# A change to a kernel

A Trainium2 kernel in Tile for eight cores. Each change is traced through the code before it is run; then its result is given, and at the end why.

## The reference

~~~python
import numpy as np
import jax
import jax.numpy as jnp
def _softmax(x, axis=-1):
    return jax.nn.softmax(x, axis=axis)
def _gelu(x):
    return jax.nn.gelu(x, approximate=True)
def _silu(x):
    return jax.nn.silu(x)
def _sigmoid(x):
    return jax.nn.sigmoid(x)
def _layernorm(x, axis=-1, eps=1e-05):
    m = jnp.mean(x, axis=axis, keepdims=True)
    v = jnp.var(x, axis=axis, keepdims=True)
    return (x - m) / jnp.sqrt(v + eps)
def _scatter_add(tgt, idx, src, axis=0):
    return tgt.at[idx].add(src)
def _segment_sum(src, seg, n):
    return jax.ops.segment_sum(src, seg, n)
kernel_name = 'mk_xattn_ffn_d1_seqx_r8_ecbbb5'
def setup_float32(seed: int=0):
    np.random.seed(seed)
    _w = jnp.asarray
    def _rec_inputs():
        import jax
        import jax.numpy as jnp
        _rk = jax.random.key(0)
        x = -0.000125 + 0.9999 * jax.random.normal(jax.random.fold_in(_rk, 1), (64, 128, 128), jnp.float32)
        _lenS = 128 - jax.random.randint(jax.random.fold_in(_rk, 7), (64,), 0, max(1, 128 // 4) + 1, jnp.int32)
        _lenS2 = 77 - jax.random.randint(jax.random.fold_in(_rk, 8), (64,), 0, max(1, 77 // 4) + 1, jnp.int32)
        _ctx_768P = jax.random.normal(jax.random.fold_in(_rk, 11), (64, 16, 96), jnp.float32)
        _ctx_768c = jax.random.dirichlet(jax.random.fold_in(_rk, 511), 0.3 * jnp.ones((16,), jnp.float32), (64, 77))
        _ctx_768t = jnp.einsum('bsk,bkd->bsd', _ctx_768c, _ctx_768P)
        _ctx_768t = _ctx_768t * jax.lax.rsqrt(jnp.mean(jnp.square(_ctx_768t)) + 1e-12) * 0.953939
        ctx_768 = 0.00272024 + 0.999456 * (_ctx_768t + 0.3 * jax.random.normal(jax.random.fold_in(_rk, 611), (64, 77, 96), jnp.float32))
        return (x, ctx_768)
    x, ctx_768 = _rec_inputs()
    def _L0_xattn_setup():
        import jax, jax.numpy as jnp
        import numpy as np
        HEADS = 16
        DIM_HEAD = 64
        SCALE = DIM_HEAD ** (-0.5)
        QUERY_DIM = 128
        CONTEXT_DIM = 96
        INNER_DIM = HEADS * DIM_HEAD
        key = jax.random.key(0)
        ks = jax.random.split(key, 7)
        B, Nq, Nk = (8, 512, 77)
        x = jax.random.normal(ks[0], (B, Nq, QUERY_DIM), dtype=jnp.float32)
        context = jax.random.normal(ks[1], (B, Nk, CONTEXT_DIM), dtype=jnp.float32)
        Wq = jax.random.normal(ks[2], (QUERY_DIM, INNER_DIM), dtype=jnp.float32) * QUERY_DIM ** (-0.5)
        Wk = jax.random.normal(ks[3], (CONTEXT_DIM, INNER_DIM), dtype=jnp.float32) * CONTEXT_DIM ** (-0.5)
        Wv = jax.random.normal(ks[4], (CONTEXT_DIM, INNER_DIM), dtype=jnp.float32) * CONTEXT_DIM ** (-0.5)
        Wo = jax.random.normal(ks[5], (INNER_DIM, QUERY_DIM), dtype=jnp.float32) * INNER_DIM ** (-0.5)
        bo = jnp.zeros((QUERY_DIM,), dtype=jnp.float32)
        return {'x': x, 'context': context, 'Wq': Wq, 'Wk': Wk, 'Wv': Wv, 'Wo': Wo, 'bo': bo}
    _L0_xattn_all = _L0_xattn_setup()
    _L0_xattn_in = {k: v for k, v in _L0_xattn_all.items() if k in ('Wq', 'Wk', 'Wv', 'Wo', 'bo')}
    del _L0_xattn_all
    def _L0_ffn_setup():
        import jax, jax.numpy as jnp
        import numpy as np
        HIDDEN = 128
        INNER = 512
        def _weight_quant(w):
            scale = 1.0 / jnp.clip(jnp.mean(jnp.abs(w)), 1e-05)
            wq = jnp.clip(jnp.round(w * scale), -1.0, 1.0) / scale
            return w + jax.lax.stop_gradient(wq - w)
        def _act_quant(x):
            scale = 127.0 / jnp.clip(jnp.max(jnp.abs(x), axis=-1, keepdims=True), 1e-05)
            xq = jnp.clip(jnp.round(x * scale), -128.0, 127.0) / scale
            return x + jax.lax.stop_gradient(xq - x)
        def _bitlinear(x, w):
            return jnp.einsum('bsi,oi->bso', _act_quant(x), _weight_quant(w))
        key = jax.random.key(0)
        k0, k1, k2, k3 = jax.random.split(key, 4)
        x = jax.random.normal(k0, (4, 256, HIDDEN), dtype=jnp.float32)
        w_gate = jax.random.normal(k1, (INNER, HIDDEN), dtype=jnp.float32) / np.sqrt(HIDDEN)
        w_up = jax.random.normal(k2, (INNER, HIDDEN), dtype=jnp.float32) / np.sqrt(HIDDEN)
        w_down = jax.random.normal(k3, (HIDDEN, INNER), dtype=jnp.float32) / np.sqrt(INNER)
        return {'x': x, 'w_gate': w_gate, 'w_up': w_up, 'w_down': w_down}
    _L0_ffn_all = _L0_ffn_setup()
    _L0_ffn_in = {k: v for k, v in _L0_ffn_all.items() if k in ('w_gate', 'w_up', 'w_down')}
    del _L0_ffn_all
    return {'x': x, 'ctx_768': ctx_768, 'L0_xattn_Wq': _L0_xattn_in['Wq'], 'L0_xattn_Wk': _L0_xattn_in['Wk'], 'L0_xattn_Wv': _L0_xattn_in['Wv'], 'L0_xattn_Wo': _L0_xattn_in['Wo'], 'L0_xattn_bo': _L0_xattn_in['bo'], 'L0_ffn_w_gate': _L0_ffn_in['w_gate'], 'L0_ffn_w_up': _L0_ffn_in['w_up'], 'L0_ffn_w_down': _L0_ffn_in['w_down']}
def reference_float32(x, ctx_768, L0_xattn_Wq, L0_xattn_Wk, L0_xattn_Wv, L0_xattn_Wo, L0_xattn_bo, L0_ffn_w_gate, L0_ffn_w_up, L0_ffn_w_down):
    import jax
    import jax.numpy as jnp
    def _L0_xattn_ref(x, context, Wq, Wk, Wv, Wo, bo):
        import jax, jax.numpy as jnp
        import numpy as np
        HEADS = 16
        DIM_HEAD = 64
        SCALE = DIM_HEAD ** (-0.5)
        QUERY_DIM = 128
        CONTEXT_DIM = 96
        INNER_DIM = HEADS * DIM_HEAD
        B, Nq, _ = x.shape
        Nk = context.shape[1]
        q = x @ Wq
        k = context @ Wk
        v = context @ Wv
        q = q.reshape(B, Nq, HEADS, DIM_HEAD).transpose(0, 2, 1, 3)
        k = k.reshape(B, Nk, HEADS, DIM_HEAD).transpose(0, 2, 1, 3)
        v = v.reshape(B, Nk, HEADS, DIM_HEAD).transpose(0, 2, 1, 3)
        sim = jnp.einsum('bhid,bhjd->bhij', q, k) * SCALE
        attn = jax.nn.softmax(sim, axis=-1)
        out = jnp.einsum('bhij,bhjd->bhid', attn, v)
        out = out.transpose(0, 2, 1, 3).reshape(B, Nq, INNER_DIM)
        return out @ Wo + bo
    def _L0_ffn_ref(x, w_gate, w_up, w_down):
        import jax, jax.numpy as jnp
        import numpy as np
        HIDDEN = 128
        INNER = 512
        def _weight_quant(w):
            scale = 1.0 / jnp.clip(jnp.mean(jnp.abs(w)), 1e-05)
            wq = jnp.clip(jnp.round(w * scale), -1.0, 1.0) / scale
            return w + jax.lax.stop_gradient(wq - w)
        def _act_quant(x):
            scale = 127.0 / jnp.clip(jnp.max(jnp.abs(x), axis=-1, keepdims=True), 1e-05)
            xq = jnp.clip(jnp.round(x * scale), -128.0, 127.0) / scale
            return x + jax.lax.stop_gradient(xq - x)
        def _bitlinear(x, w):
            return jnp.einsum('bsi,oi->bso', _act_quant(x), _weight_quant(w))
        gate = jax.nn.silu(_bitlinear(x, w_gate))
        up = _bitlinear(x, w_up)
        return _bitlinear(gate * up, w_down)
    x = x + _L0_xattn_ref(_layernorm(x, axis=-1), ctx_768, L0_xattn_Wq, L0_xattn_Wk, L0_xattn_Wv, L0_xattn_Wo, L0_xattn_bo)
    x = x + _L0_ffn_ref(_layernorm(x, axis=-1), L0_ffn_w_gate, L0_ffn_w_up, L0_ffn_w_down)
    return x
_drawn_inputs = setup_float32
def setup_float32(seed=0):
    import zlib
    import numpy as np
    out = dict(_drawn_inputs(seed))
    spreads = {'L0_xattn_bo': (0.0, 0.1)}
    factors = {}
    for name, (base, spread) in spreads.items():
        noise = np.random.default_rng([zlib.crc32(name.encode()), seed]).standard_normal(out[name].shape)
        drawn = base * np.exp(spread * noise) if base else spread * noise
        out[name] = jnp.asarray(drawn.astype(out[name].dtype))
    for name, factor in factors.items():
        out[name] = (out[name] * factor).astype(out[name].dtype)
    return out
def setup_inputs():
    return {k: jnp.asarray(v).astype(jnp.bfloat16) for k, v in setup_float32(0).items()}
def reference(**inputs):
    out = reference_float32(**{k: v.astype(jnp.float32) for k, v in inputs.items()})
    return jax.tree.map(lambda v: v.astype(jnp.bfloat16), out)
~~~

## The kernel

This version passes the check below.

~~~python
import concourse.bass as bass
import concourse.replica_groups as rg
from concourse import mybir
from concourse.masks import make_identity
BF = mybir.dt.bfloat16
F16 = mybir.dt.float16
F32 = mybir.dt.float32
I32 = mybir.dt.int32
ALU = mybir.AluOpType
ACTF = mybir.ActivationFunctionType
AX = mybir.AxisListType
ET = mybir.EngineType
ALL = ("core_a", "core_b", "hbm")
G = 4
NK = 77
LIMIT = 1e25
RND = 1536.0
def input_shard_spec():
    return {"x": (ALL, None, None), "ctx_768": (ALL, None, None)}
def peer(arm, logical):
    node = arm.node_id_4
    dst = rg.logical_to_physical_core_id(logical % 128, node)
    a = rg.CoreAddress.from_physical(dst)
    return a.pnc, a.rid, rg.get_dma_mask_from_physical(arm.pa.phys, dst)
def arrivals(arm):
    base, node = arm.logical - arm.logical % 8, arm.node_id_4
    me = rg.logical_to_physical_core_id(base % 128, node)
    return sum(
        rg.get_dma_mask_from_physical(rg.logical_to_physical_core_id((base + r) % 128, node), me).bit_count()
        for r in range(1, 8)
    )
def kernel(tc, ins, outs):
    nc = tc.nc
    out = outs[0]
    V, A, P, T, S = nc.vector, nc.scalar, nc.gpsimd, nc.tensor, nc.sync
    from contextlib import ExitStack
    with ExitStack() as es:
        cst = es.enter_context(tc.sbuf_pool(name="cst", bufs=1))
        wk = es.enter_context(tc.sbuf_pool(name="wk", bufs=3))
        ps = es.enter_context(tc.psum_pool(name="ps", bufs=2))
        recv = [cst.tile([128, 7, 256], BF, name=f"recv{g}") for g in range(G)]
        x_sb = cst.tile([128, G, 2, 128], BF, name="x_sb")
        ctx_sb = cst.tile([128, 5, 96], BF, name="ctx_sb")
        wq_sb = cst.tile([128, 1024], BF, name="wq_sb")
        wk_sb = cst.tile([128, 1024], BF, name="wk_sb")
        wv_sb = cst.tile([128, 1024], BF, name="wv_sb")
        wo_sb = cst.tile([128, 8, 128], BF, name="wo_sb")
        bo_sb = cst.tile([128, 128], BF, name="bo_sb")
        wf_sb = cst.tile([128, 3, 512], BF, name="wf_sb")
        x_v = ins["x"].rearrange("(g b) t d -> g (b t) d", g=G).rearrange("g (p j) d -> p g j d", j=2)
        c_v = ins["ctx_768"].rearrange("b k c -> (b k) c")
        S.dma_start(out=x_sb[:, 0:1], in_=x_v[:, 0:1])
        A.dma_start(out=ctx_sb[:, 0:4], in_=c_v[0:512].rearrange("(c p) d -> p c d", p=128))
        A.dma_start(out=ctx_sb[0:104, 4], in_=c_v[512:616])
        S.dma_start(out=wk_sb[0:96], in_=ins["L0_xattn_Wk"][:, :])
        S.dma_start(out=x_sb[:, 1:G], in_=x_v[:, 1:G])
        S.dma_start(out=wq_sb[:], in_=ins["L0_xattn_Wq"][:, :])
        A.dma_start(out=wv_sb[0:96], in_=ins["L0_xattn_Wv"][:, :])
        S.dma_start(out=wo_sb[:], in_=ins["L0_xattn_Wo"].rearrange("(c p) o -> p c o", p=128))
        S.dma_start(out=bo_sb[:], in_=ins["L0_xattn_bo"].rearrange("(o d) -> o d", o=1).to_broadcast([128, 128]))
        S.dma_start(out=wf_sb[:, 0], in_=ins["L0_ffn_w_gate"].rearrange("(p c) d -> p (c d)", c=4))
        S.dma_start(out=wf_sb[:, 1], in_=ins["L0_ffn_w_up"].rearrange("(p c) d -> p (c d)", c=4))
        S.dma_start(out=wf_sb[:, 2], in_=ins["L0_ffn_w_down"][:, :])
        idb = cst.tile([128, 128], BF, name="idb")
        make_identity(nc, idb[:])
        idh = cst.tile([128, 128], F16, name="idh")
        one0 = cst.tile([128, 128], BF, name="one0")
        V.memset(one0[:], 1.0)
        onef = cst.tile([128, 128], F32, name="onef")
        P.memset(onef[:], 1.0)
        avg = cst.tile([128, 128], BF, name="avg")
        V.memset(avg[:], 1.0 / 128)
        mhalf = cst.tile([128, G, 2], F32, name="mhalf")
        V.memset(mhalf[:], -0.5)
        wake = cst.tile([128, 1], F32, name="wake")
        A.activation(wake[:], one0[:, 0:1], ACTF.Exp)
        xnT = cst.tile([128, G, 256], BF, name="xnT")
        ctxT = cst.tile([128, 616], BF, name="ctxT")
        V.memset(wk_sb[96:128], 0.0)
        V.memset(wv_sb[96:128], 0.0)
        V.memset(ctxT[96:128], 0.0)
        QT = cst.tile([128, G, 8, 256], BF, name="QT")
        KT = cst.tile([128, G, 8, 154], BF, name="KT")
        VV = cst.tile([128, 8, 16, 66], BF, name="VV")
        V.memset(VV[64:128, 0:2], 0.0)
        ptb = [cst.tile([128, 2, 4, 128], BF, name=f"ptb{i}") for i in range(3)]
        V.memset(ptb[0][64:128], 0.0)
        P.memset(ptb[1][64:128], 0.0)
        P.memset(VV[0:NK, 0:2, :, 64:65], 1.0)
        P.tensor_copy(idh[:], idb[:])
        den = cst.tile([128, 8, 2, 2, 4], F32, name="den")
        x1 = cst.tile([128, G, 2, 128], F32, name="x1")
        wgu = cst.tile([128, 2, 512], BF, name="wgu")
        wd = cst.tile([128, 4, 128], BF, name="wd")
        xo = cst.tile([128, G, 256], BF, name="xo")
        ot = cst.tile([128, G, 8, 2, 2, 64], BF, name="ot")
        mv1 = cst.tile([128, G, 2, 2], F32, name="mv1")
        rs1 = cst.tile([128, G, 2], F32, name="rs1")
        nb1 = cst.tile([128, G, 2], F32, name="nb1")
        def evac(eng, dst, src):
            if eng is A:
                A.copy(dst, src)
            else:
                V.tensor_copy(dst, src)
        def stats(dst, src, nm):
            st = wk.tile([128, 2, 6], F32, name=f"st_{nm}", tag="st")
            for j in range(2):
                V.bn_stats(st[:, j], src[:, j])
            for j in range(2):
                V.bn_aggr(dst[:, j], st[:, j])
        st1 = cst.tile([128, G, 2, 6], F32, name="st1")
        def ln1_stats(g):
            for j in range(2):
                V.bn_stats(st1[:, g, j], x_sb[:, g, j])
            for j in range(2):
                V.bn_aggr(mv1[:, g, j], st1[:, g, j])
        def ln1_rstd(gs):
            V.tensor_scalar(rs1[:, gs], mv1[:, gs, :, 1], 1e-5, None, ALU.add)
            P.tensor_tensor(rs1[:, gs], rs1[:, gs], mhalf[:, gs], ALU.pow)
        def ln1_shift(gs):
            V.scalar_tensor_tensor(nb1[:, gs], mv1[:, gs, :, 0], -1.0, rs1[:, gs], ALU.mult, ALU.mult)
        xns = {}
        def ln1_apply(g, eng):
            xn = wk.tile([128, 2, 128], BF, name=f"xn{g}", tag="xn")
            for j in range(2):
                eng.tensor_scalar(xn[:, j], x_sb[:, g, j], rs1[:, g, j:j + 1], nb1[:, g, j:j + 1], ALU.mult, ALU.add)
            xns[g] = xn
        def ln1_t(g):
            xn = xns.pop(g)
            pt = ps.tile([128, 2, 128], BF, name=f"xt{g}", tag="sm", bufs=3)
            for j in range(2):
                T.transpose(pt[:, j], xn[:, j], idb[:])
            V.tensor_copy(xnT[:, g], pt[:].rearrange("p j t -> p (j t)"))
        def ctx_t():
            pt = ps.tile([96, 616], BF, name="ctxT_ps", tag="sm", bufs=3)
            for c in range(5):
                n = 128 if c < 4 else 104
                T.transpose(pt[:, c * 128:c * 128 + n], ctx_sb[0:n, c], idb[0:n, 0:n])
            A.copy(ctxT[0:96], pt[:])
        def qt(g, c, eng):
            pq = ps.tile([128, 2, 256], F32, name=f"q{g}{c}", tag="sm", bufs=3)
            for i in range(2):
                T.matmul(pq[:, i], wq_sb[:, bass.ts(2 * c + i, 128)], xnT[:, g], start=True, stop=True)
            evac(eng, QT[:, g, 2 * c:2 * c + 2], pq[:])
        def kt(g, c, eng):
            n = 3 if c < 2 else 2
            pk = ps.tile([128, 3, 154], F32, name=f"k{g}{c}", tag="sm", bufs=3)
            for i in range(n):
                T.matmul(pk[:, i], wk_sb[:, bass.ts(3 * c + i, 128)], ctxT[:, g * 154:(g + 1) * 154], start=True, stop=True)
            evac(eng, KT[:, g, 3 * c:3 * c + n], pk[:, 0:n])
        def vv(b, i, eng):
            pv = ps.tile([NK, 512], F32, name=f"v{b}{i}", tag="sm", bufs=3)
            T.matmul(pv[:], ctxT[:, b * NK:(b + 1) * NK], wv_sb[:, bass.ts(i, 512)], start=True, stop=True)
            evac(eng, VV[0:NK, b, 8 * i:8 * i + 8, 0:64], pv[:].rearrange("k (h d) -> k h d", d=64))
        pts, ons, pTs = {}, {}, {}
        sps, oks = {}, {}
        def scores(n):
            b, c = divmod(n, 2)
            g, hb = divmod(b, 2)
            sp = [ps.tile([NK, 4, 128], F32, name=f"s{n}{s}", tag="s", bufs=3) for s in range(2)]
            for i in range(4):
                for s in range(2):
                    pr = 4 * c + i
                    rows = slice(64 * s, 64 * s + 64)
                    T.matmul(
                        sp[s][:, i].rearrange("k (j p) -> k j p", j=2),
                        KT[rows, g, pr, hb * NK:(hb + 1) * NK],
                        QT[rows, g, pr].rearrange("d (j h p) -> d j h p", j=2, h=2)[:, :, hb],
                        start=True, stop=True,
                    )
            sps[n] = sp
        def expo(n, s):
            A.activation(ptb[n % 3][0:NK, s], sps[n][s][:], ACTF.Exp, scale=0.125)
        def heads_mm(n, s):
            b, c = divmod(n, 2)
            pt = ptb[n % 3]
            o = ps.tile([128, 4, 65], F32, name=f"o{n}{s}", tag="o", bufs=2)
            for i in range(4):
                T.matmul(o[:, i], pt[:, s, i], VV[:, b, 2 * (4 * c + i) + s, 0:65], start=True, stop=True)
            V.reciprocal(den[:, b, c, s], o[:, :, 64])
            oks[n, s] = o
        def heads_norm(n, s, eng=V):
            b, c = divmod(n, 2)
            o = oks.pop((n, s))
            if c == 0 and s == 0:
                ons[b] = wk.tile([128, 2, 4, 2, 64], BF, name=f"on{b}", tag="on")
            if eng is A:
                for i in range(4):
                    A.mul(ons[b][:, c, i, s], o[:, i, 0:64], den[:, b, c, s, i:i + 1])
            else:
                src = o[:, :, 0:64]
                if eng is P:
                    raw = wk.tile([128, 4, 64], F32, name=f"raw{n}{s}", tag="raw")
                    A.copy(raw[:], src)
                    src = raw[:]
                eng.tensor_tensor(
                    ons[b][:, c, :, s], src,
                    den[:, b, c, s].unsqueeze(2).to_broadcast([128, 4, 64]), ALU.mult,
                )
            if c == 1 and s == 1:
                g, hb = divmod(b, 2)
                ob = ons.pop(b)
                for j in range(2):
                    S.dma_start_transpose(
                        out=ot[:, g, :, j, hb],
                        in_=ob[64 * j:64 * j + 64].rearrange("p c i s d -> p (c i s d)"),
                    )
        xb = cst.tile([128, 2, 2, 128], F32, name="xb")
        def bias(g):
            for j in range(2):
                P.tensor_tensor(xb[:, g, j], x_sb[:, g, j], bo_sb[:], ALU.add)
        ys = {}
        def wo_mm(g, j):
            if j == 0:
                ys[g] = ps.tile([128, 2, 128], F32, name=f"y{g}", tag="sm", bufs=3)
            if g >= 2:
                T.matmul(ys[g][:, j], idb[:], x_sb[:, g, j], start=True, stop=False)
                T.matmul(ys[g][:, j], avg[:], bo_sb[:], start=False, stop=False)
            for pr in range(8):
                T.matmul(ys[g][:, j], ot[:, g, pr, j].rearrange("p h t -> p (h t)"), wo_sb[:, pr], start=pr == 0 and g < 2, stop=pr == 7)
        def wo_add(g):
            if g < 2:
                V.tensor_tensor(x1[:, g], ys[g][:], xb[:, g], ALU.add)
            else:
                A.copy(x1[:, g], ys[g][:])
        asum = cst.tile([128, 3], F32, name="asum")
        wm = cst.tile([128, 4], F32, name="wm")
        wr = cst.tile([128, 3], F32, name="wr")
        wc = cst.tile([128, 4], F32, name="wc")
        t1s = []
        def ternary_sum(w):
            V.tensor_reduce(asum[:, w:w + 1], wf_sb[:, w], AX.X, ALU.add, apply_absolute_value=True)
        def ternary_mean():
            msum = ps.tile([128, 3], F32, name="msum", tag="sm", bufs=3)
            T.matmul(msum[:], onef[:], asum[:], start=True, stop=True)
            V.tensor_scalar(wm[:, 0:3], msum[:], 1.0 / 65536, 1e-5, ALU.mult, ALU.max)
        def ternary_mean2():
            V.reciprocal(wr[:], wm[:, 0:3])
            P.tensor_tensor(wm[:, 3:4], wm[:, 1:2], wm[:, 2:3], ALU.mult)
            P.tensor_scalar(wc[:, 0:4], wm[:, 0:4], 1.0 / 127, 0.0, ALU.mult, ALU.add)
            P.tensor_scalar(wc[:, 1:2], wr[:, 1:2], 1e-5, 0.0, ALU.mult, ALU.add)
            for w in range(3):
                t1 = wk.tile([128, 512], F16, name=f"t1{w}", tag="t1")
                P.tensor_scalar(t1[:], wf_sb[:, w], wr[:, w:w + 1], RND, ALU.mult, ALU.add)
                t1s.append(t1)
        def ternary_clip(w):
            V.tensor_scalar(t1s[w][:], t1s[w][:], RND + 1.0, RND - 1.0, ALU.min, ALU.max)
        def ternary_b(w):
            t1 = t1s[w]
            pw = ps.tile([128, 4, 128], F16, name=f"pw{w}", tag="sm", bufs=3)
            for c in range(4):
                src = t1[:, bass.ts(c, 128)] if w < 2 else t1[:].rearrange("o (p c) -> o c p", c=4)[:, c]
                T.transpose(pw[:, c], src, idh[:])
            dst = wgu[:, w] if w < 2 else wd[:].rearrange("p c o -> p (c o)")
            A.activation(dst, pw[:].rearrange("p c o -> p (c o)"), ACTF.Copy, bias=-RND)
        hqs, dhs = {}, {}
        mv2 = cst.tile([128, G, 2, 2], F32, name="mv2")
        st2 = cst.tile([128, G, 2, 6], F32, name="st2")
        rs2 = cst.tile([128, G, 2], F32, name="rs2")
        c2 = cst.tile([128, G, 2, 128], F32, name="c2")
        am2 = cst.tile([128, G, 2], F32, name="am2")
        ri2 = cst.tile([128, G, 2], F32, name="ri2")
        f2 = cst.tile([128, G, 2], F32, name="f2")
        dq2 = cst.tile([128, G, 3, 2], F32, name="dq2")
        q2 = cst.tile([128, 8, 128], F16, name="q2")
        qT2 = cst.tile([128, 8, 128], BF, name="qT2")
        sg2 = cst.tile([128, 3, 512], F32, name="sg2")
        h2 = cst.tile([128, 3, 512], F32, name="h2")
        ah2 = cst.tile([128, 8], F32, name="ah2")
        def ln2(g):
            def stat():
                for j in range(2):
                    V.bn_stats(st2[:, g, j], x1[:, g, j] if g < 2 else ys[g][:, j])
            def aggr():
                for j in range(2):
                    V.bn_aggr(mv2[:, g, j], st2[:, g, j])
            def eps():
                V.tensor_scalar(rs2[:, g], mv2[:, g, :, 1], 1e-5, None, ALU.add)
                for j in range(2):
                    P.tensor_scalar(c2[:, g, j], x1[:, g, j], -1.0, mv2[:, g, j, 0:1], ALU.mult, ALU.add)
                P.tensor_tensor(rs2[:, g], rs2[:, g], mhalf[:, g], ALU.pow)
            def amax():
                V.tensor_reduce(am2[:, g], c2[:, g], AX.X, ALU.max, apply_absolute_value=True)
            def scale():
                V.tensor_tensor(am2[:, g], am2[:, g], rs2[:, g], ALU.mult)
            def floor():
                V.tensor_scalar(am2[:, g], am2[:, g], 1e-5, None, ALU.max)
            def recip():
                V.reciprocal(ri2[:, g], am2[:, g])
            def factor():
                V.scalar_tensor_tensor(f2[:, g], ri2[:, g], -127.0, rs2[:, g], ALU.mult, ALU.mult)
                P.tensor_tensor(
                    dq2[:, g, 0:2], am2[:, g].unsqueeze(1).to_broadcast([128, 2, 2]),
                    wc[:, 0:4:3].unsqueeze(2).to_broadcast([128, 2, 2]), ALU.mult,
                )
                P.tensor_tensor(dq2[:, g, 2], ri2[:, g], wc[:, 1:2].to_broadcast([128, 2]), ALU.mult)
            return [stat, aggr, eps, amax, scale, floor, recip, factor]
        qTs, pus, sgs, hTs = {}, {}, {}, {}
        def quant_x(t):
            g, j = divmod(t, 2)
            P.tensor_scalar(q2[:, t], c2[:, g, j], f2[:, g, j:j + 1], RND, ALU.mult, ALU.add)
        def codes_t(t, eng=A):
            pq = ps.tile([128, 128], F16, name=f"pq{t}", tag="sm", bufs=3)
            T.transpose(pq[:], q2[:, t], idh[:])
            if eng is A:
                A.activation(qT2[:, t], pq[:], ACTF.Copy, bias=-RND)
            else:
                V.tensor_scalar(qT2[:, t], pq[:], -RND, None, ALU.add)
        def gate_up(t, again=False):
            g, j = divmod(t, 2)
            nm, tag, bufs = (f"{t}r", "sm", 3) if again else (f"{t}", "s", 3)
            pg = ps.tile([128, 512], F32, name=f"pg{nm}", tag=tag, bufs=bufs)
            T.matmul(pg[:], qT2[:, t], wgu[:, 0], start=True, stop=True)
            if t not in pus:
                pus[t] = ps.tile([128, 512], F32, name=f"pu{nm}", tag=tag, bufs=bufs)
            T.matmul(pus[t][:], qT2[:, t], wgu[:, 1], start=True, stop=True)
            A.activation(sg2[:, t % 3], pg[:], ACTF.Silu, scale=dq2[:, g, 0, j:j + 1])
        ths = {}
        def hid_mul(t):
            V.tensor_tensor(h2[:, t % 3], sg2[:, t % 3], pus.pop(t)[:], ALU.mult)
        def hid_max(t):
            V.tensor_reduce(ah2[:, t:t + 1], h2[:, t % 3], AX.X, ALU.max, apply_absolute_value=True)
        def hid_floor(t):
            g, j = divmod(t, 2)
            th = wk.tile([128, 1], F32, name=f"th{t}", tag="th")
            V.tensor_scalar(th[:], ah2[:, t:t + 1], 1.0 / 127, dq2[:, g, 2, j:j + 1], ALU.mult, ALU.max)
            ths[t] = th
        def hid_q(t, eng):
            g, j = divmod(t, 2)
            th = ths.pop(t)
            fh = wk.tile([128, 1], F32, name=f"fh{t}", tag="fh")
            V.reciprocal(fh[:], th[:])
            hq = wk.tile([128, 512], F16, name=f"hq{t}", tag="hq")
            eng.tensor_scalar(hq[:], h2[:, t % 3], fh[:], RND, ALU.mult, ALU.add)
            dh = wk.tile([128, 1], F32, name=f"dh{t}", tag="dh", bufs=4)
            P.tensor_tensor(dh[:], th[:], dq2[:, g, 1, j:j + 1], ALU.mult)
            hqs[t], dhs[t] = hq, dh
        def hidden_t(t):
            hq = hqs.pop(t)
            parts = 1 if t < 7 else 2
            hTs[t] = []
            for i in range(parts):
                n = 4 // parts
                ph = ps.tile([128, n, 128], F16, name=f"ph{t}{i}", tag="sm", bufs=3)
                for k in range(n):
                    T.transpose(ph[:, k], hq[:, bass.ts(i * n + k, 128)], idh[:])
                hT = wk.tile([128, n, 128], BF, name=f"hT{t}{i}", tag=f"hTs{parts}")
                if i == 0:
                    A.activation(hT[:], ph[:], ACTF.Copy, bias=-RND)
                else:
                    V.tensor_scalar(hT[:], ph[:], -RND, None, ALU.add)
                hTs[t] += [hT[:, k] for k in range(n)]
        pys = {}
        def down(t):
            hT = hTs.pop(t)
            py = ps.tile([128, 128], F32, name=f"py{t}", tag="o", bufs=2)
            for k in range(4):
                T.matmul(py[:], hT[k], wd[:, k], start=k == 0, stop=k == 3)
            pys[t] = py
        def result(t):
            g, j = divmod(t, 2)
            if t < 6:
                yo = wk.tile([128, 128], F32, name=f"yo{t}", tag="yo")
                A.mul(yo[:], pys.pop(t)[:], dhs.pop(t)[:])
                P.tensor_tensor(xo[:, g, bass.ts(j, 128)], yo[:], x1[:, g, j], ALU.add)
            else:
                V.scalar_tensor_tensor(xo[:, g, bass.ts(j, 128)], pys.pop(t)[:], dhs.pop(t)[:], x1[:, g, j], ALU.mult, ALU.add)
        gd = cst.tile([128, 4], F32, name="gd")
        gi = cst.tile([1, 1], I32, name="gi")
        def guard_part(i):
            part = den[:, 0:7] if i == 0 else den[:, 7:8]
            V.tensor_reduce(gd[:, i:i + 1], part, AX.XYZW, ALU.max)
            V.tensor_reduce(gd[:, 2 + i:3 + i], part, AX.XYZW, ALU.min)
        def guard_flags():
            V.tensor_scalar(gd[:, 0:2], gd[:, 0:2], LIMIT, None, ALU.is_le)
            V.tensor_scalar(gd[:, 2:4], gd[:, 2:4], 1.0 / LIMIT, None, ALU.is_ge)
        def guard_sum():
            pg = ps.tile([1, 1], F32, name="guard", tag="o", bufs=2)
            for i in range(4):
                T.matmul(pg[:], onef[:, 0:1], gd[:, i:i + 1], start=i == 0, stop=i == 3)
            return pg
        def guard_load():
            return nc.values_load(gi[:], engines=[ET.PE, ET.Activation, ET.DVE, ET.Pool, ET.SP], min_val=0, max_val=512)
        def safe_heads():
            with tc.For_i(0, G) as g:
                with tc.For_i(0, 8) as pr:
                    qz = wk.tile([128, 256], BF, name="qz", tag="qz")
                    V.tensor_copy(qz[:], QT[:, bass.ds(g, 1), bass.ds(pr, 1)].rearrange("d a b t -> d (a b t)"))
                    kz = wk.tile([128, 2, 154], BF, name="kz", tag="kz")
                    V.memset(kz[:], 0.0)
                    for s in range(2):
                        rows = slice(64 * s, 64 * s + 64)
                        V.tensor_copy(kz[rows, s], KT[rows, bass.ds(g, 1), bass.ds(pr, 1)].rearrange("d a b k -> d (a b k)"))
                    for j in range(2):
                        for hb in range(2):
                            nm = f"{j}{hb}"
                            pe = wk.tile([64, 2, NK], BF, name=f"gp{nm}", tag="gp")
                            mx = wk.tile([64, 3, 2], F32, name=f"gm{nm}", tag="gm")
                            for s in range(2):
                                sp = ps.tile([64, NK], F32, name=f"gs{nm}{s}", tag="sm", bufs=3)
                                T.matmul(sp[:], qz[:, 128 * j + 64 * hb:128 * j + 64 * hb + 64], kz[:, s, hb * NK:(hb + 1) * NK], start=True, stop=True)
                                V.tensor_reduce(mx[:, 0, s:s + 1], sp[:], AX.X, ALU.max)
                                V.tensor_scalar(mx[:, 0, s:s + 1], mx[:, 0, s:s + 1], -0.125, None, ALU.mult)
                                A.activation(pe[:, s], sp[:], ACTF.Exp, scale=0.125, bias=mx[:, 0, s:s + 1])
                            V.tensor_reduce(mx[:, 1], pe[:], AX.X, ALU.add)
                            V.reciprocal(mx[:, 2], mx[:, 1])
                            pq = ps.tile([NK, 2, 64], BF, name=f"gt{nm}", tag="sm", bufs=3)
                            for s in range(2):
                                T.transpose(pq[:, s], pe[:, s], idb[0:64, 0:64])
                            pt = wk.tile([NK, 2, 64], BF, name=f"gq{nm}", tag="gq")
                            V.tensor_copy(pt[:], pq[:])
                            o = ps.tile([64, 2, 64], F32, name=f"go{nm}", tag="o", bufs=2)
                            for s in range(2):
                                vh = VV[0:NK, bass.ds(2 * g + hb, 1), bass.ds(2 * pr + s, 1), 0:64].rearrange("k a b e -> k (a b e)")
                                T.matmul(o[:, s], pt[:, s], vh, start=True, stop=True)
                            on = wk.tile([64, 2, 64], BF, name=f"gn{nm}", tag="gn")
                            for s in range(2):
                                V.tensor_scalar(on[:, s], o[:, s], mx[:, 2, s:s + 1], None, ALU.mult)
                            po = ps.tile([128, 64], BF, name=f"gr{nm}", tag="sm", bufs=3)
                            T.transpose(po[:], on[:].rearrange("t s e -> t (s e)"), idb[0:64, 0:64])
                            V.tensor_copy(ot[:, bass.ds(g, 1), bass.ds(pr, 1), j, hb].rearrange("d a b t -> d (a b t)"), po[:])
        warm = ps.tile([128, 8, 128], BF, name="warm", tag="sm", bufs=3)
        for i in range(24):
            T.transpose(warm[:, i % 8], idb[:], idb[:])
        es.enter_context(tc.manual_schedule(engines={ET.PE, ET.Activation, ET.DVE, ET.Pool}))
        def spin(k):
            w = ps.tile([128, 128], BF, name="spin", tag="o", bufs=2)
            for _ in range(k):
                T.transpose(w[:], idb[:], idb[:])
        nop = lambda: None
        ln1_stats(0)
        ln1_rstd(slice(0, 1))
        ln1_stats(1)
        ctx_t()
        spin(7)
        kt(0, 0, A)
        kt(0, 1, A)
        kt(0, 2, A)
        spin(3)
        ln1_shift(slice(0, 1))
        ln1_apply(0, V)
        ln1_t(0)
        vv(0, 0, A)
        spin(3)
        ln1_stats(2)
        qt(0, 0, V)
        qt(0, 1, A)
        qt(0, 2, V)
        scores(0)
        expo(0, 0)
        qt(0, 3, A)
        expo(0, 1)
        ln1_stats(3)
        ln1_rstd(slice(1, G))
        vv(0, 1, V)
        ln1_shift(slice(1, G))
        ln1_apply(1, P)
        P.memset(ptb[2][64:128], 0.0)
        ln1_apply(2, P)
        ln1_apply(3, P)
        for b in range(2, 8):
            P.memset(VV[64:128, b], 0.0)
            P.memset(VV[0:NK, b, :, 64:65], 1.0)
            if b == 3:
                bias(1)
        units = [[] for n in range(16)]
        units[0] = [lambda: vv(1, 0, A), lambda: vv(1, 1, V)]
        for g in range(1, G):
            units[4 * g - 4] += [lambda g=g: (ln1_t(g), kt(g, 0, A))]
            units[4 * g - 3] += [lambda g=g: kt(g, 1, A), lambda g=g: qt(g, 0, V), lambda g=g: qt(g, 1, A)]
            units[4 * g - 2] += [lambda g=g: kt(g, 2, A), lambda g=g: qt(g, 2, V), lambda g=g: qt(g, 3, A)]
            units[4 * g - 1] += [lambda g=g: vv(2 * g, 0, A), lambda g=g: vv(2 * g, 1, V), nop]
            units[4 * g] += [lambda g=g: vv(2 * g + 1, 0, A), lambda g=g: vv(2 * g + 1, 1, V)]
        units[12] += [lambda: ternary_b(0)]
        units[13] += [nop, lambda: ternary_b(1), nop]
        units[14] += [nop, lambda: wo_mm(2, 0), lambda: wo_mm(2, 1)]
        units[15] += [nop, nop, nop]
        later = [(2, lambda: ternary_sum(0)), (3, lambda: ternary_sum(1)), (4, lambda: ternary_sum(2))]
        bias(0)
        for g in range(G - 1):
            if g < 2:
                later += [(4 * g + 6, lambda g=g: wo_mm(g, 0)), (4 * g + 6, lambda g=g: wo_mm(g, 1))]
                later += [(4 * g + 6, lambda g=g: wo_add(g))]
            if g == 0:
                later += [(6, ternary_mean), (6, ternary_mean2)]
            if g < 2:
                later += [(4 * g + 6, f) for f in ln2(g)]
            if g == 0:
                later += [(9, lambda w=w: ternary_clip(w)) for w in range(3)]
            if g == 1:
                later += [(12, lambda: quant_x(0)), (12, lambda: quant_x(1)), (13, lambda: quant_x(2)), (13, lambda: quant_x(3))]
        def slot(n):
            if later and later[0][0] <= n:
                later.pop(0)[1]()
        for n in range(15):
            u = units[n]
            scores(n + 1)
            expo(n + 1, 0)
            u[0]()
            heads_mm(n, 0)
            slot(n)
            expo(n + 1, 1)
            u[1]()
            heads_norm(n, 0)
            slot(n)
            heads_mm(n, 1)
            slot(n)
            u[2]()
            heads_norm(n, 1)
            slot(n)
        while later:
            slot(15)
        A.activation(wake[:], wake[:], ACTF.Silu)
        heads_mm(15, 0)
        codes_t(0, V)
        codes_t(1, V)
        heads_norm(15, 0)
        heads_mm(15, 1)
        wo_add(2)
        norm2 = ln2(2)
        norm2[0]()
        guard_part(1)
        gate_up(0)
        heads_norm(15, 1, P)
        norm2[1]()
        norm2[2]()
        guard_part(0)
        guard_flags()
        codes_t(2)
        codes_t(3)
        gate_up(1)
        pg = guard_sum()
        hid_mul(0)
        V.tensor_copy(gi[:], pg[:])
        ternary_b(2)
        hid_max(0)
        norm2[3]()
        norm2[4]()
        gate_up(2)
        hid_mul(1)
        norm2[5]()
        norm2[6]()
        norm2[7]()
        ok = guard_load()
        with tc.If(ok < 512, preferred_fallthrough_block=False):
            safe_heads()
            for g in range(G - 1):
                wo_mm(g, 0)
                wo_mm(g, 1)
                wo_add(g)
                for f in ln2(g):
                    f()
            for t in range(4):
                quant_x(t)
            for t in range(4):
                codes_t(t)
            for t in range(3):
                gate_up(t, True)
                if t < 2:
                    hid_mul(t)
                if t == 0:
                    hid_max(t)
        quant_x(4)
        quant_x(5)
        o_v = out.rearrange("(r g b) t d -> g r (b t) d", r=8, g=G).rearrange("g r (p j) d -> g p r (j d)", j=2)
        late = [lambda: wo_add(3)] + ln2(3) + [lambda: (quant_x(6), quant_x(7))]
        spots = {1: 4, 2: 5, 3: 1}
        def ffn_step(t):
            n = spots.get(t, 0)
            def step():
                nonlocal n
                if n > 0:
                    late.pop(0)()
                    n -= 1
            if 1 <= t < 6:
                gate_up(t + 2)
            if 1 <= t < 8:
                hid_max(t)
            step()
            if t == 0:
                step()
                step()
            if 1 <= t < 7:
                hid_mul(t + 1)
            step()
            if t < 8:
                hid_floor(t)
            step()
            if 3 <= t < 8:
                result(t - 3)
            if t < 8:
                hid_q(t, V if t == 7 else P)
            while n > 0:
                step()
            if 1 <= t < 9:
                hidden_t(t - 1)
            if t >= 2:
                down(t - 2)
            if t == 8:
                result(5)
            if t == 9:
                result(6)
                result(7)
            if t == 0:
                codes_t(4)
                wo_mm(3, 0)
                wo_mm(3, 1)
            if t == 1:
                codes_t(5)
            if t == 3:
                codes_t(6)
                codes_t(7)
        for t in range(2):
            ffn_step(t)
        with tc.collective(replica_groups=[list(range(8))], shared_outs=[r[:] for r in recv], sems=G) as cc:
            def send(g):
                for arm in tc.SwitchCoreId([ET.Pool, ET.SP]):
                    rank = arm.logical % 8
                    if rank == 0:
                        S.dma_start(out=o_v[g, :, 0], in_=xo[:, g])
                        cc.wait_entry_barrier(synchronizes=[recv[g][:]])
                        cc.wait_inc(cc.sems[g], arrivals(arm), acquire=[recv[g][:]])
                        S.dma_start(out=o_v[g, :, 1:8], in_=recv[g][:])
                    else:
                        pnc, rid, mask = peer(arm, arm.logical - rank)
                        cc.remote_dma(recv[g][:, rank - 1], xo[:, g], remote_sem=cc.sems[g],
                                      pid=pnc, routing_id=rid, dma_engine_mask=mask)
            for t in range(2, 10):
                ffn_step(t)
                if t >= 4 and t % 2 == 0:
                    send((t - 4) // 2)
            send(3)
~~~

## The check

Each version is built for the chip and then run in the instruction-level simulator with its race detector on. The run must end, and the outputs must be finite and agree with the reference within bounds. A version can fail by a data race, a semaphore race, a deadlock, NaN or inf, wrong values, a read of memory that it has not written, or a refusal by the build. The simulator fills memory that was never written with NaN and refuses most reads of bytes that still belong to an earlier tile. Tile gives a tile its slot at its first write; tiles of one tag take their slots in the order in which the code first writes them, while other ready work may be reordered; a deadlock over slots is found when the kernel is built.

## Change 1, to the kernel above

~~~diff
--- before.py
+++ after.py
@@ -188,16 +188,11 @@
                 for i in range(4):
                     A.mul(ons[b][:, c, i, s], o[:, i, 0:64], den[:, b, c, s, i:i + 1])
             else:
-                src = o[:, :, 0:64]
-                if eng is P:
-                    raw = wk.tile([128, 4, 64], F32, name=f"raw{n}{s}", tag="raw")
-                    A.copy(raw[:], src)
-                    src = raw[:]
                 eng.tensor_tensor(
-                    ons[b][:, c, :, s], src,
+                    ons[b][:, c, :, s], o[:, :, 0:64],
                     den[:, b, c, s].unsqueeze(2).to_broadcast([128, 4, 64]), ALU.mult,
                 )
-            if c == 1 and s == 1:
+            if c == 1 and s == 1 and b < 7:
                 g, hb = divmod(b, 2)
                 ob = ons.pop(b)
                 for j in range(2):
@@ -205,6 +200,11 @@
                         out=ot[:, g, :, j, hb],
                         in_=ob[64 * j:64 * j + 64].rearrange("p c i s d -> p (c i s d)"),
                     )
+        def last_t(c):
+            pt = ps.tile([128, 4, 128], BF, name=f"ot_ps{c}", tag="sm", bufs=3)
+            for i in range(4):
+                T.transpose(pt[:, i], ons[7][:, c, i].rearrange("p s d -> p (s d)"), idb[:])
+            A.copy(ot[:, 3, 4 * c:4 * c + 4, :, 1], pt[:].rearrange("p i (j t) -> p i j t", j=2))
         xb = cst.tile([128, 2, 2, 128], F32, name="xb")
         def bias(g):
             for j in range(2):
@@ -267,34 +267,42 @@
         sg2 = cst.tile([128, 3, 512], F32, name="sg2")
         h2 = cst.tile([128, 3, 512], F32, name="h2")
         ah2 = cst.tile([128, 8], F32, name="ah2")
-        def ln2(g):
+        def ln2_stats(g):
             def stat():
                 for j in range(2):
-                    V.bn_stats(st2[:, g, j], x1[:, g, j] if g < 2 else ys[g][:, j])
+                    V.bn_stats(st2[:, g, j], x1[:, g, j])
             def aggr():
                 for j in range(2):
                     V.bn_aggr(mv2[:, g, j], st2[:, g, j])
-            def eps():
-                V.tensor_scalar(rs2[:, g], mv2[:, g, :, 1], 1e-5, None, ALU.add)
+            def centre():
                 for j in range(2):
                     P.tensor_scalar(c2[:, g, j], x1[:, g, j], -1.0, mv2[:, g, j, 0:1], ALU.mult, ALU.add)
-                P.tensor_tensor(rs2[:, g], rs2[:, g], mhalf[:, g], ALU.pow)
+            return [stat, aggr, centre]
+        def ln2_scales(g0, g1):
+            gs, n = slice(g0, g1), g1 - g0
+            def eps():
+                V.tensor_scalar(rs2[:, gs], mv2[:, gs, :, 1], 1e-5, None, ALU.add)
+                P.tensor_tensor(rs2[:, gs], rs2[:, gs], mhalf[:, gs], ALU.pow)
             def amax():
-                V.tensor_reduce(am2[:, g], c2[:, g], AX.X, ALU.max, apply_absolute_value=True)
+                V.tensor_reduce(am2[:, gs], c2[:, gs], AX.X, ALU.max, apply_absolute_value=True)
             def scale():
-                V.tensor_tensor(am2[:, g], am2[:, g], rs2[:, g], ALU.mult)
+                V.tensor_tensor(am2[:, gs], am2[:, gs], rs2[:, gs], ALU.mult)
             def floor():
-                V.tensor_scalar(am2[:, g], am2[:, g], 1e-5, None, ALU.max)
+                V.tensor_scalar(am2[:, gs], am2[:, gs], 1e-5, None, ALU.max)
             def recip():
-                V.reciprocal(ri2[:, g], am2[:, g])
+                V.reciprocal(ri2[:, gs], am2[:, gs])
             def factor():
-                V.scalar_tensor_tensor(f2[:, g], ri2[:, g], -127.0, rs2[:, g], ALU.mult, ALU.mult)
-                P.tensor_tensor(
-                    dq2[:, g, 0:2], am2[:, g].unsqueeze(1).to_broadcast([128, 2, 2]),
-                    wc[:, 0:4:3].unsqueeze(2).to_broadcast([128, 2, 2]), ALU.mult,
-                )
-                P.tensor_tensor(dq2[:, g, 2], ri2[:, g], wc[:, 1:2].to_broadcast([128, 2]), ALU.mult)
-            return [stat, aggr, eps, amax, scale, floor, recip, factor]
+                V.scalar_tensor_tensor(f2[:, gs], ri2[:, gs], -127.0, rs2[:, gs], ALU.mult, ALU.mult)
+                for g in range(g0, g1):
+                    P.tensor_tensor(
+                        dq2[:, g, 0:2], am2[:, g].unsqueeze(1).to_broadcast([128, 2, 2]),
+                        wc[:, 0:4:3].unsqueeze(2).to_broadcast([128, 2, 2]), ALU.mult,
+                    )
+                    P.tensor_tensor(dq2[:, g, 2], ri2[:, g], wc[:, 1:2].to_broadcast([128, 2]), ALU.mult)
+            return [eps, amax, scale, floor, recip, factor]
+        def ln2(g):
+            st, sc = ln2_stats(g), ln2_scales(g, g + 1)
+            return [*st, *sc]
         qTs, pus, sgs, hTs = {}, {}, {}, {}
         def quant_x(t):
             g, j = divmod(t, 2)
@@ -514,33 +522,26 @@
         heads_mm(15, 0)
         codes_t(0, V)
         codes_t(1, V)
+        wo_add(2)
+        heads_mm(15, 1)
+        gate_up(0)
         heads_norm(15, 0)
-        heads_mm(15, 1)
-        wo_add(2)
-        norm2 = ln2(2)
-        norm2[0]()
         guard_part(1)
-        gate_up(0)
-        heads_norm(15, 1, P)
-        norm2[1]()
-        norm2[2]()
+        heads_norm(15, 1)
         guard_part(0)
         guard_flags()
+        last_t(0)
         codes_t(2)
         codes_t(3)
         gate_up(1)
         pg = guard_sum()
         hid_mul(0)
         V.tensor_copy(gi[:], pg[:])
-        ternary_b(2)
         hid_max(0)
-        norm2[3]()
-        norm2[4]()
+        last_t(1)
         gate_up(2)
         hid_mul(1)
-        norm2[5]()
-        norm2[6]()
-        norm2[7]()
+        ternary_b(2)
         ok = guard_load()
         with tc.If(ok < 512, preferred_fallthrough_block=False):
             safe_heads()
@@ -548,7 +549,7 @@
                 wo_mm(g, 0)
                 wo_mm(g, 1)
                 wo_add(g)
-                for f in ln2(g):
+                for f in ln2(g) if g < 2 else []:
                     f()
             for t in range(4):
                 quant_x(t)
@@ -560,11 +561,9 @@
                     hid_mul(t)
                 if t == 0:
                     hid_max(t)
-        quant_x(4)
-        quant_x(5)
         o_v = out.rearrange("(r g b) t d -> g r (b t) d", r=8, g=G).rearrange("g r (p j) d -> g p r (j d)", j=2)
-        late = [lambda: wo_add(3)] + ln2(3) + [lambda: (quant_x(6), quant_x(7))]
-        spots = {1: 4, 2: 5, 3: 1}
+        late = ln2_stats(2) + ln2_stats(3) + ln2_scales(2, 4) + [lambda: [quant_x(t) for t in range(4, 8)]]
+        spots = {0: 5, 1: 8}
         def ffn_step(t):
             n = spots.get(t, 0)
             def step():
@@ -574,6 +573,10 @@
                     n -= 1
             if 1 <= t < 6:
                 gate_up(t + 2)
+            if t == 0:
+                wo_mm(3, 0)
+                wo_mm(3, 1)
+                wo_add(3)
             if 1 <= t < 8:
                 hid_max(t)
             step()
@@ -601,11 +604,9 @@
             if t == 9:
                 result(6)
                 result(7)
-            if t == 0:
+            if t == 1:
                 codes_t(4)
-                wo_mm(3, 0)
-                wo_mm(3, 1)
-            if t == 1:
+            if t == 2:
                 codes_t(5)
             if t == 3:
                 codes_t(6)
~~~

### Trace

1. The hunks in order.
 - `heads_norm`: the Pool branch and tag `raw` go, and the DMA transposes run only for `b < 7`.
 - `last_t(c)` is new: four PE transposes into an `sm` bank, then an ACT copy into `ot[:, 3, 4c:4c+4, :, 1]`.
 - `ln2` splits into `ln2_stats` (3 functions) and `ln2_scales(g0, g1)` (6). The statistics read `x1` for every g.
 - The tail after the loop is reordered, and `norm2` and `heads_norm(15, 1, P)` go.
 - In the If, `ln2` runs for g < 2 only.
 - `quant_x(4)` and `quant_x(5)` move into `late`. `late` and `spots` are new, and `wo_mm(3)`, `wo_add(3)`, `codes_t(4)` and `codes_t(5)` move.

2. Does `last_t` produce the layout that the DMA gave? The DMA took `ob[64j:64j+64]` flattened as (c i s d), 1024 columns, into `ot[:, g, :, j, hb]`. Chunk pr = 4c+i therefore holds 128 rows (s d) and 64 tokens. `last_t` transposes `ons[7][:, c, i]` as (s d): 128 tokens by 128 becomes (s d) by tokens. The scores are ordered `(j p)`, so token = 64j + t. The copy splits `p i (j t)` into [128,4,2,64], and the target has the same shape with strides 256, 128 and 1. With b = 7, g = 3 and hb = 1, the index is right. The values agree.

3. Operands of `last_t`. Input, identity and PSUM output are all bf16, as a transpose needs. The tile is 4*128*2 = 1024 bytes, within one bank. The Trainium skill (PSUM) says a transpose of 2-byte elements writes aligned pairs correctly for unit step and even runs, which 128-element runs satisfy. ACT reads PSUM at any dtype and writes SBUF. Legal.

4. Who writes `ons[7]` before the read? `heads_norm(14, 0)` allocates it and fills c=0, s=0; `heads_norm(14, 1)` fills s=1. `heads_norm(15, 0)` and `heads_norm(15, 1)` fill c=1, and both are written before `last_t(1)`. For b = 7 the pop is skipped, so the key is still present. The other half, `ot[:, 3, :, :, 0]`, comes from b = 6, whose transposes still run at n = 13. All of `ot[:, 3]` has a writer.

5. Does the new tail order deadlock over slots or queues?
 - DVE: reciprocal for (15,0), codes 0 and 1, reciprocal for (15,1), norm (15,0), guard part 1, norm (15,1), guard part 0, flags, `hid_mul(0)`, the `gi` copy, `hid_max(0)`, `hid_mul(1)`.
 - PE: `o` for (15,0), codes 0 and 1, `o` for (15,1), gate_up 0, `last_t(0)`, codes 2 and 3, gate_up 1, the guard sum, `last_t(1)`, gate_up 2, `ternary_b(2)`.
 - ACT: `wo_add(2)`, Silu 0, copy 0, codes 2 and 3, Silu 1, copy 1, Silu 2, the `wd` write.
 - Tag `sm` (3): y2, pq0, pq1 fill it. ot_ps0 needs one back; `wo_add(2)` and the two DVE reads are earlier and depend on nothing later. pq2, pq3, ot_ps1, pw2 follow, each freed by an ACT instruction earlier on ACT's queue than the next one needed.
 - Tag `o` (2): the guard tile needs o(15,0) or o(15,1) released, and their norms precede the flags that the guard sum needs.
 - Tag `s` (3): pg0, pu0, pg1 fill it; pu1 takes pg0's slot after Silu 0, pg2 takes a slot freed by Silu 1 or `hid_mul(0)`, and pu2 takes another. `hid_mul(0)` does not need gate_up 2.
 No cycle appears.

6. The main-loop queue `later` grows, since `ln2(g)` now has 9 entries instead of 8. Four slots per n: n=6 takes wo_mm, wo_mm, wo_add, mean; n=7 takes mean2 and three of `ln2(0)`; n=8 four more; n=9 the last two, clip 0 and clip 1; n=10 clip 2, `wo_mm(1,0)`, `wo_mm(1,1)`, `wo_add(1)`; n=11 and n=12 eight of `ln2(1)`; n=13 the ninth and quant 0 to 2; n=14 quant 3. `ternary_b(0)` at n=12 follows clip 0. At n=10, y1 holds one `sm` slot while `qt(3, 3)` takes another of the three, so nothing sticks. Codes 0 to 3 come after the loop, with `q2` written.

7. `ln2_scales` shapes. For `(2, 4)`: `rs2[:, 2:4]` is [128,2,2], `mv2[:, 2:4, :, 1]` matches, and `c2[:, 2:4]` is [128,2,2,128] reduced on X to [128,2,2]. For `(g, g+1)` the same holds with a leading 1. The `dq2` part loops over g. Could `centre` before `eps` break anything? It needs only `x1` and `mv2`, both earlier, and the power follows the add into `rs2`.

8. `late` has 3 + 3 + 6 + 1 = 13 entries; `spots` gives 5 + 8 = 13. Step 0 has one step, two more for t == 0, one after `hid_mul`, one after `hid_floor`: stat 2, aggr 2, centre 2, stat 3, aggr 3. `wo_add(3)` is called above the first step, so `x1[:, 3]` exists for stat 3. Step 1: centre 3, eps, amax, then in the while loop scale, floor, recip, factor and the quantisation of 4 to 7. Nothing is left over and no pop meets an empty list.

9. Do consumers follow? `codes_t(4)` closes step 1, after its quantisation, and gate_up 4 opens step 2. `codes_t(5)` closes step 2 and gate_up 5 opens step 3. Codes 6 and 7 stay at step 3, with gate_up 6 at step 4. `dq2[:, 2:4]` is set in step 1, before Silu 4. In step 1 Pool runs centre 3, the power, `hid_q(1)`, `dq2`, then quantisation. DVE's scale waits on the power, which waits only on the earlier add; `hid_q(1)` needs `th` and `fh`, written before scale. PE's `codes_t(4)` stands behind `hidden_t(0)`, whose `hq` is from step 0. Each wait points backwards.

10. The If. On the safe path, `wo_add(2)` rewrites `x1[:, 2]`; statistics for g = 2 now run only after the If, as does quantisation of tiles 4 and 5. `safe_heads` rewrites all of `ot`, including g = 3, before `wo_mm(3)`. Only `pus[2]` in tag `s` stays live across it, and the If's pools are `sm` and `o`. Both paths give fresh data.

11. The removed waits: the dropped DMA transposes carried only `ot` for b = 7, now ordered PE to ACT to PE through tile dependencies. The old DVE read of `ys[2]` becomes a read of the fp32 copy `x1[:, 2]`, with equal values. The send section keeps its order, since results 0 and 1 still precede `send(0)`.

12. Forecast: no fault found. The riskiest new access is `last_t` writing `ot[:, 3, ..., 1]` beside the b = 6 transposes. The index match in step 2 and the writers in step 4 close it. What remains is doubt over an unseen builder check.

Verdict before the run: it passes the check (chance of passing: 90 in 100).

### Result

The version passed the check.

## Why change 1 passed

A near version produced NaN or inf:

~~~text
concourse.bass_interp.WorkerFailure: Worker process crashed during simulation: 1 (exit code 1), 2 (exit code 1), 3 (exit code 1), 4 (exit code 1), 5 (exit code 1), 6 (exit code 1), 7 (exit code 1), 8 (exit code 1)
Worker 1 raised bass_rust.NonfiniteError: pq4_1443 has 16384 nan elements, 100%
(The other workers' errors are in this exception's `raised`, and on stderr.)
~~~

From that version to this one:

~~~diff
--- before.py
+++ after.py
@@ -564,5 +564,5 @@
         o_v = out.rearrange("(r g b) t d -> g r (b t) d", r=8, g=G).rearrange("g r (p j) d -> g p r (j d)", j=2)
         late = ln2_stats(2) + ln2_stats(3) + ln2_scales(2, 4) + [lambda: [quant_x(t) for t in range(4, 8)]]
-        spots = {0: 3, 1: 7, 2: 3}
+        spots = {0: 5, 1: 8}
         def ffn_step(t):
             n = spots.get(t, 0)
~~~

The easiest place to break is the handover from `late` to `codes_t(4)`. `late` holds 3 + 3 + 6 + 1 = 13 entries, and the last is the lambda that runs `quant_x` for tiles 4 to 7, the first writer of `q2[:, 4]`. `codes_t(4)` stands at the end of step 1. With `spots = {0: 5, 1: 8}`, step 0 pops five entries and step 1 the other eight, the last five of them in its `while n > 0` loop, which comes before `codes_t(4)`.

The near version spends the same 13 entries as 3 + 7 + 3. Step 0 pops the three functions for g = 2. Step 1 pops the three for g = 3 and then `eps`, `amax`, `scale` and `floor`. `recip`, `factor` and the quantising lambda wait for step 2. `T.transpose(pq[:], q2[:, t], idh[:])` for t = 4 is therefore written before any writer of `q2[:, 4]`. The message agrees: `pq4_1443` is the whole 128 x 128 tile, 16384 NaN elements, 100%.

The deciding rule comes from the code and the check. A tile dependency orders a read only after a write already written, and memory never written holds NaN.

The `last_t` indices also hold, since the passing run shows no fault there. The If body runs only when `ok < 512`, and nothing printed shows that the run entered it, so that path rests on step 10 of the trace.

On a chip. No chip run of this version is shown, and a pass in the simulator leaves that open.

The trace in hindsight. The forecast was right. Steps 8 and 9 decided it. Step 8 counted 13 entries against 5 + 8, placed the quantisation of tiles 4 to 7 in step 1's while loop, and step 9 put `codes_t(4)` after it. That is exactly the order the near version breaks. The closing step named `last_t` as the riskiest access, and the near run shows a second place as delicate, though the trace had closed it too. The pass settles the doubt left over an unseen builder check, and the slot order argued in step 5.

To carry over. When deferred work is handed out by a table of counts, check not only that the counts sum to the list's length but that the step holding each producer is written before the first consumer, here `quant_x` before `codes_t(4)`.
